# A change to a kernel

A Trainium2 kernel in raw Bass. Each change is traced through the code before it is run; then its result is given, and at the end why.

## The inputs

From the reference program:

~~~python
kernel_name = 'mk_conv_seq_d2_conv_nchw256_r4_748b8f'
~~~

The reference program's inputs, by name, type and shape:

~~~text
x: float32 [4, 64, 32, 32]
L0_conv_W_value: float32 [64, 64]
L0_conv_b_value: float32 [64]
L0_conv_W_off: float32 [64, 64]
L0_conv_b_off: float32 [64]
L0_conv_W_attn: float32 [64, 32]
L0_conv_b_attn: float32 [32]
L0_conv_W_out: float32 [64, 64]
L0_conv_b_out: float32 [64]
L1_conv_move0_bias: float32 [1, 64, 1, 1]
L1_conv_conv_w: float32 [64, 64, 3, 3]
L1_conv_bn_gamma: float32 [64]
L1_conv_bn_beta: float32 [64]
L1_conv_move1_bias: float32 [1, 64, 1, 1]
L1_conv_prelu_a: float32 [64]
L1_conv_move2_bias: float32 [1, 64, 1, 1]
~~~

## The kernel

This version passes the check below. Parts that the changes do not touch are left out, as marked.

~~~python
from contextlib import ExitStack
import numpy as np
import concourse.bass as bass
from concourse import mybir
F32 = mybir.dt.float32
BF16 = mybir.dt.bfloat16
I32 = mybir.dt.int32
ALU = mybir.AluOpType
ACT = mybir.ActivationFunctionType
AX = mybir.AxisListType
B, C, H, W = 4, 64, 32, 32
HEADS, POINTS = 8, 4
HD = C // HEADS
HP = HEADS * POINTS
NQ = H * W
PAIR = 2
G = B // PAIR
P = PAIR * C
YH = 2
RH = H // YH
HALF = RH * W
NCH = HALF // P
TAPS = 4
NT = TAPS * TAPS
ZERO, MINUS, PLUS, OUTER = range(4)
SHIFT = {ZERO: 0, MINUS: -1, PLUS: 1}
PAD = 2
ZONE = 12
ROWS_IN_ORDER = (ZERO, OUTER, MINUS, PLUS)
COLUMNS_IN_ORDER = (ZERO, MINUS, PLUS, OUTER)
ROWS = YH * TAPS
LAST = ROWS * TAPS - 1
FIRST_PAIR = 8
THIRD_FROM = 12
SPREADS = [(t,) for t in range(FIRST_PAIR)] + [(t, t + 1) for t in range(FIRST_PAIR, LAST, 2)]
SWAPPED = [taps[1] for taps in SPREADS if len(taps) == 2]
SUM_FROM = {1: 2, 5: 6, 8: 10, 16: 18, 20: 22, 24: 26}
SUMS_BEHIND = {6: 1, 9: 5, 15: 8, 23: 16, 26: 20, 29: 24}
DVE_COLUMNS = [2] + [0] * (ROWS - 1)
GPSIMD_LINES = (0, 1, 2)
POSITIONS = [(yh, d) for yh in range(YH) for d in (1, 0)]
HATS = [(0, 1, ZERO), (0, 0, ZERO), (0, 0, MINUS), (0, 0, PLUS), (0, 0, OUTER), (0, 1, OUTER), (0, 1, MINUS), (0, 1, PLUS)]
HATS += [(1, 1, ZERO), (1, 1, OUTER), (1, 1, MINUS), (1, 1, PLUS), (1, 0, ZERO), (1, 0, MINUS), (1, 0, PLUS), (1, 0, OUTER)]
DISTANCES = [hat for hat in HATS if hat[2] != OUTER]
VP = H + 2 * PAD
VC = 2 * (W - ZONE + 2 * PAD)
HW = W // 2
CP = W + 2
K = 3
BN_EPS = 1e-5
p_bv, p_bo, p_move0, p_gamma, p_beta, p_move1, p_prelu, p_move2 = range(8)
p_off = 8
p_att = p_off + 2
p_pos = p_att + HP
NPRM = p_pos + W
def constants():
    j = np.arange(W)
    sel = np.zeros((P, G, P), np.float32)
    for g in range(G):
        for i in range(PAIR):
            for h in range(HEADS):
                row = g * C + i * HP + h * POINTS
                at = (i ^ g) * C + h * HD
                sel[row:row + POINTS, g, at:at + HD] = 1.0
    eye = np.eye(C)
    avg = np.block([[eye, eye], [eye, eye]]) * 0.5
    diff = np.block([[eye, -eye], [-eye, eye]]) * 0.5
    rows = [j, -j, [-SHIFT[k] for k in SHIFT], [0.5, 0.0, -0.5], [-1.5, -1.0, -1.5]]
    rows = np.tile(np.concatenate(rows)[None], (P, 1))
    return np.concatenate([rows, sel.reshape(P, G * P), np.eye(P), avg, diff], 1).astype(np.float32)
def bf16_of(v):
    bits = np.asarray(v, np.float32).view(np.uint32)
    return (bits & np.uint32(0xFFFF0000)).view(np.float32)
def positions_in_parts():
    j = np.arange(W)
    left = (np.linspace(0.0, 1.0, W) * W - 0.5 - j).astype(np.float32)
    parts = np.zeros((P, W), np.float32)
    for n in range(3):
        parts[n] = bf16_of(left)
        left = left - parts[n]
    assert not left.any()
    return parts
c_abs, c_neg = 0, W
c_tap = 2 * W
c_mid = c_tap + len(SHIFT)
c_far = c_mid + 3
c_sel = c_far + 3
c_eye = c_sel + G * P
c_avg = c_eye + P
c_dif = c_avg + P
NCONST = c_dif + P
def deformable_attention_then_binary_conv(nc, x, const, w_in, w_out, params, w_conv, w_abs, out):
    ctx = ExitStack()
    with ctx:
        def sb(name, shape, dt=F32):
            return ctx.enter_context(nc.sbuf_tensor(name, shape, dt))
        def sem(name):
            return ctx.enter_context(nc.semaphore(name))
        xs = sb("xs", [P, G, NQ])
        cst = sb("cst", [P, NCONST])
        win = sb("win", [P, 3 * PAIR * HP + P])
        wp = win[:, 0:3 * PAIR * HP].rearrange("p (k n) -> p k n", k=3)
        wv = win[:, 3 * PAIR * HP:]
        wo = sb("wo", [P, P])
        ones = sb("ones", [P, P])
        top_ones = sb("top_ones", [P, P])
        ones_b = sb("ones_b", [P, P], BF16)
        pos_b = sb("pos_b", [P, W], BF16)
        prm = sb("prm", [P, NPRM])
        wcf = sb("wcf", [P, K * K * C])
        wab = sb("wab", [P, K * K * C])
        wcb = sb("wcb", [P, K * K, C], BF16)
        vpad = sb("vpad", [P, G, VP, VC])
        vswap = sb("vswap", [P, G, VP, VC])
        u = sb("u", [P, 2, YH, HALF])
        tab = sb("tab", [P, 4, HALF])
        hat = sb("hat", [P, YH, 2, TAPS, HALF])
        RY = 6
        ays = sb("ays", [P, RY, HALF])
        lsub = sb("lsub", [P, YH, HALF])
        ex = sb("ex", [P, YH, HALF])
        prob = sb("prob", [P, YH, HALF])
        lmax = sb("lmax", [P, YH, HALF // POINTS])
        lsum = sb("lsum", [P, YH, HALF // POINTS])
        lrec = sb("lrec", [P, YH, HALF // POINTS])
        RA, RAP = 3, 6
        a = sb("a", [P, RA, HALF])
        ap = sb("ap", [P, RAP, HALF])
        PR = 12
        prod = sb("prod", [P, PR, G, HALF])
        over_sum = sb("over", [P, 6])
        overt = lsub
        flag = sb("flag", [1, 10])
        flagi = sb("flagi", [1, 1], I32)
        x1 = sb("x1", [P, G, NQ])
        x1n = sb("x1n", [P, HALF])
        sg = sb("sg", [P, G, CP, CP], BF16)
        wabs = sb("wabs", [P, K * K * C])
        bns = sb("bns", [P, G * YH, 6])
        mv = sb("mv", [P, 2])
        st = sb("st", [P, 17])
        spare = prod[:].rearrange("p r g n -> p (r g n)")
        def share(i, n, of=spare):
            return of[:, i * NQ:(i + n) * NQ]
# ... lines 145 to 149 left out
        banks = [ctx.enter_context(nc.psum_tensor(f"banks{i}", [P, G, HALF], F32)) for i in range(4)]
        bank = [banks[i // 2][:, i % 2, :] for i in range(8)]
        ps_w = [banks[0], banks[1], banks[3]]
        NW = len(ps_w)
# ... lines 154 to 158 left out
        SOFTMAX_PARTS = [(0, 0, HALF // 2), (0, HALF // 2, HALF), (1, 0, HALF)]
# ... lines 160 to 211 left out
        s_y = sem("conv_ready")
        s_bns = sem("bn_stats_done")
        s_mv = sem("bn_aggregated")
        s_pair = sem("bn_paired")
        s_st = sem("bn_steps")
        s_sd = sem("bn_root")
        s_k = sem("bn_scale_ready")
        s_shift = sem("bn_shift_steps")
        s_z = sem("z_ready")
        s_r = sem("relu_ready")
        s_q = sem("line_ready")
        s_l = sem("gpsimd_line_ready")
        s_res = sem("result_ready")
        s_done = sem("stored")
        s_ga = sem("g_weights_ready")
        s_gw = sem("g_spread_ready")
        s_gt = sem("g_probs_turned")
        s_gd = sem("g_steps")
        s_gc = sem("g_accumulated")
        s_go = sem("g_projected")
        s_gx = sem("g_x1_ready")
        s_gs = sem("g_signs_ready")
        s_gn = sem("g_x1_placed")
        def chunk(t, g, yh):
            return t[:, g, yh * HALF:(yh + 1) * HALF]
        def chunk_of(images, g, yh):
            src = images[PAIR * g:PAIR * (g + 1)].rearrange("b c h w -> (b c) (h w)")
            return src[:, yh * HALF:(yh + 1) * HALF]
        def rows(ap):
            return ap.rearrange("p (y x) -> p y x", x=W)
        def along(ap, d):
            n = ap.shape[1]
            return ap.unsqueeze(1).to_broadcast([P, RH, n]) if d == 0 else ap.unsqueeze(2).to_broadcast([P, n, W])
        def grouped(ap):
            return ap.rearrange("p (n k) -> p n k", k=POINTS)
        def spread_points(ap):
            return ap.unsqueeze(2).to_broadcast([P, ap.shape[1], POINTS])
        def sel_of(g):
            return cst[:, c_sel + g * P:c_sel + (g + 1) * P]
        def shape_of(t):
            yh, ky, kx = tap_of(t)
            return RH if ky != OUTER else ZONE, W if kx != OUTER else 2 * ZONE
        def size_of(t):
            n_rows, n_columns = shape_of(t)
            return n_rows * n_columns
        def first_row_of(yh, k):
            return RH - ZONE if yh and k == OUTER else 0
        def rows_of(yh, k):
            first = first_row_of(yh, k)
            return slice(first * W, (first + (RH if k != OUTER else ZONE)) * W)
        def both_zones(ap):
            r = rows(ap)
            return bass.AP(r.tensor, r.offset, [r.ap[0], [W, ap.shape[1] // W], [W - ZONE, 2], [1, ZONE]])
        def in_zones(ap):
            return ap.rearrange("p (y s x) -> p y s x", s=2, x=ZONE)
        def v_window(t, g):
            yh, ky, kx = tap_of(t)
            v = vswap if t in SWAPPED else vpad
            n_rows = shape_of(t)[0]
            if ky == OUTER:
                y0 = yh * (H - ZONE + 2 * PAD)
            else:
                y0 = PAD + yh * RH + SHIFT[ky]
            if kx == OUTER:
                return v[:, g, y0:y0 + n_rows, :].rearrange("p g y (s x) -> p g (y s) x", s=2)[:, :, :, 0:ZONE]
            x0 = PAD + SHIFT[kx]
            return v[:, g, y0:y0 + n_rows, x0:x0 + W]
        def values_of(g, yh):
            y0 = PAD + yh * RH
            return vpad[:, g, y0:y0 + RH, PAD:PAD + W]
        def as_window(t, ap):
            return ap.rearrange("p g (n x) -> p g n x", x=W if tap_of(t)[2] != OUTER else ZONE)
        def tap_of(t):
            n, column = divmod(t, TAPS)
            yh, row = divmod(n, TAPS)
            return yh, ROWS_IN_ORDER[row], COLUMNS_IN_ORDER[column]
        def is_gpsimds(t):
            return t % TAPS >= DVE_COLUMNS[t // TAPS]
        def own_index(t):
            return sum(is_gpsimds(k) == is_gpsimds(t) for k in range(t))
        def taps_of(gpsimd):
            return [t for t in range(NT * YH) if is_gpsimds(t) == gpsimd]
        def weights_at(t):
            n = size_of(t)
            return ap[:, own_index(t) % RAP, 0:n] if is_gpsimds(t) else a[:, own_index(t) % RA, 0:n]
        def factors_of(t):
            yh, ky, kx = tap_of(t)
            factor = ays[:, t // TAPS % RY, rows_of(yh, ky)]
            if kx == OUTER:
                first = first_row_of(yh, ky) * 2 * ZONE
                return both_zones(factor), in_zones(hat[:, yh, 0, kx, first:first + size_of(t)]), in_zones(weights_at(t))
            return factor, hat[:, yh, 0, kx, rows_of(yh, ky)], weights_at(t)
        def wait_for_hat(engine, yh, d, k):
            engine.wait_ge(s_hat, HATS.index((yh, d, k)) + 1)
        def products_done(t, g):
            return t + 1 + (g if t == NT * YH - 1 else 0)
        def spread_into(t):
            return ps_w[t % 2 if t < THIRD_FROM else (t - THIRD_FROM + 2) % NW]
        def unit_of(t):
            return ("sum", t) if t in SUM_FROM else ("tap", t)
        def is_swapped(unit):
            return unit[1] in SWAPPED
        def wait_for_sum(engine, t):
            k = list(SUM_FROM).index(t)
            engine.wait_ge(s_s2[k % len(s_s2)], 16 * (k // len(s_s2) + 1))
        TAPS_AFTER = {7: [4], 9: [0, 3], 11: [9, 1], 13: [7], 15: [5, 12], 17: [15], 19: [14, 8], 21: [11], 23: [13],
                      27: [19, 23, 17], 29: [25, 27, 21, 16], 31: [29]}
        TAPS_AT_END = [24, 28, 30, 20, 31]
        UNITS_AFTER = {t: [unit_of(k) for k in TAPS_AFTER[t]] for t in TAPS_AFTER}
        UNITS_AT_END = [unit_of(t) for t in TAPS_AT_END]
        UNITS = [unit for t in UNITS_AFTER for unit in UNITS_AFTER[t]] + UNITS_AT_END
        UPPER_UNITS = sum(unit[1] < NT for unit in UNITS)
        def units_done(unit, g=G - 1):
            at = UNITS.index(unit)
            return at + 1 + (g if at == len(UNITS) - 1 else 0)
        def final_chunk(n):
            yh, k = divmod(n, G)
            return yh, G - 1 - k
        def quadrant(i, g, swapped=False):
            j = i ^ g ^ swapped
            return slice(i * C, (i + 1) * C), slice(j * C, (j + 1) * C)
        block = ctx.enter_context(nc.Block())
        @block.sync
        def _(sp):
            sp.dma_start(prm[:], params).then_inc(s_prm, 16)
            sp.dma_start(chunk(xs, 1, 0), chunk_of(x, 1, 0)).then_inc(s_x[0], 16)
            sp.wait_ge(s_win, 16)
            sp.wait_ge(s_x[0], 32)
            sp.dma_start(cst[:, 0:c_avg], const[:, 0:c_avg]).then_inc(s_cst, 16)
            for g in range(G):
                sp.dma_start(chunk(xs, g, 1), chunk_of(x, g, 1)).then_inc(s_x[1], 16)
            sp.dma_start(wo[:], w_out).then_inc(s_wo, 16)
            sp.dma_start(wcf[:], w_conv).then_inc(s_late, 16)
            sp.dma_start(wab[:], w_abs).then_inc(s_late, 16)
            sp.dma_start(cst[:, c_avg:], const[:, c_avg:]).then_inc(s_late, 16)
            for yh in range(YH):
                sp.wait_ge([s_vp, s_vlow][yh], 2)
                at = slice(yh * VP // YH, (yh + 1) * VP // YH)
                for i in range(PAIR):
                    rows_in, rows_out = quadrant(i, 1)
                    sp.dma_start(vswap[rows_out, :, at], vpad[rows_in, :, at]).then_inc(s_vswap[yh], 16)
            for n in range(G * YH):
                yh, g = final_chunk(n)
                sp.wait_ge(s_res, n + 1)
                if g == 0:
                    sp.dma_start(chunk_of(out, g, yh), chunk(res, g, yh)).then_inc(s_done, 16)
                else:
                    rows_in, rows_out = quadrant(0, g)
                    sp.dma_start(chunk_of(out, g, yh)[rows_in], chunk(res, g, yh)[rows_out]).then_inc(s_done, 16)
            sp.wait_ge(s_done, 16 * (1 + PAIR) * YH)
        @block.tensor
        def _(pe):
            def base_positions(yh, d):
                at = pos_b[:, 0:W] if d == 0 else pos_b[:, yh * RH:(yh + 1) * RH]
                pe.matmul(ps_off[yh][d][:], ones_b[:], along(at, d), start=True, stop=False, skip_group_check=True)
            def offsets(yh, d):
                for g in range(G):
                    mm = pe.matmul(ps_off[yh][d][g * C:(g + 1) * C, :], wp[:, d, :], chunk(xs, g, yh), start=False, stop=True,
                                   skip_group_check=True)
                mm.then_inc(s_off, 1)
            def logits_bias(part):
                yh, first, end = SOFTMAX_PARTS[part]
                pe.matmul(ps_log[part][:, first:end], top_ones[:],
                          prm[:, p_att:p_att + HP].unsqueeze(1).to_broadcast([P, (end - first) // HP, HP]),
                          start=True, stop=False, skip_group_check=True)
            def logits(part, chunks):
                yh, first, end = SOFTMAX_PARTS[part]
                for n in chunks:
                    for g in range(G):
                        at = n * P + g * C
                        q = yh * HALF + n * P
                        mm = pe.matmul(ps_log[part][:, at:at + C], xs[:, g, q:q + P], wp[:, 2, :], start=False,
                                       stop=((n + 1) * P == end and g == G - 1), skip_group_check=True)
                if (n + 1) * P == end:
                    mm.then_inc(s_log, 1)
            def values(yh):
                for g in range(G):
                    for i in range(PAIR):
                        rows_in, rows_out = quadrant(i, g)
                        mm = pe.matmul(ps_v[yh][g][rows_out], wv[rows_in, rows_in], chunk(xs, g, yh)[rows_in], start=True, stop=True)
                mm.then_inc(s_v, 1)
            def turn(yh):
                for n in range(NCH):
                    if n == 0 or (yh == 0 and n == NCH // 2):
                        pe.wait_ge(s_prob, 3 if yh else 1 + n // (NCH // 2))
                    mm = pe.transpose(ps_att[yh][:, n * P:(n + 1) * P], prob[:, yh, n * P:(n + 1) * P], cst[:, c_eye:c_eye + P])
                mm.then_inc(s_att, 1)
            def spread(t):
                pe.wait_ge(s_ap if is_gpsimds(t) else s_a, own_index(t) + 1)
                if t == THIRD_FROM:
                    pe.wait_ge(s_ay, ROWS)
                elif t >= 2:
                    pe.wait_ge(s_p, products_done(t - (2 if t < THIRD_FROM else NW), G - 1))
                for g in range(G):
                    if t < FIRST_PAIR:
                        rows_in = slice(g * C, (g + 1) * C)
                        for i in range(PAIR):
                            rows_out = slice(i * C, (i + 1) * C)
                            mm = pe.matmul(spread_into(t)[rows_out, g, 0:size_of(t)], sel_of(g)[rows_in, rows_out], weights_at(t)[rows_in],
                                           start=True, stop=True)
                        continue
                    for i in range(PAIR):
                        rows_in = slice(g * C + i * HP, g * C + (i + 1) * HP)
                        mm = pe.matmul(spread_into(t)[quadrant(i, g, t in SWAPPED)[1], g, 0:size_of(t)],
                                       sel_of(g)[rows_in, quadrant(i, g)[1]], weights_at(t)[rows_in], start=True, stop=True)
                mm.then_inc(s_w, 1)
            def sum_flag():
                pe.wait_ge(s_ov, 6)
                pe.wait_ge(s_p, products_done(LAST - 1, G - 1))
                pe.matmul(ps_flag[0:1, 0:6], ones[:, 0:1], over_sum[:], start=True, stop=True).then_inc(s_fps, 1)
            def project_image(n, swapped, g, last):
                yh, ky, kx = tap_of(n)
                for i in range(PAIR):
                    rows_in, rows_out = quadrant(i, g, swapped)
                    source, into = prod[rows_in, n % PR, g, 0:size_of(n)], ps_out[g][rows_out, rows_of(yh, ky)]
                    if kx == OUTER:
                        source, into = in_zones(source), both_zones(into)
                    mm = pe.matmul(into, wo[rows_in, rows_in], source, start=False, stop=last, skip_group_check=True)
                return mm
# ... lines 431 to 450 left out
            def convolve_row(yh, ky, first_row, last_row):
                for kx in range(K):
                    y0 = yh * RH + first_row + ky
                    for g in range(G):
                        for i in range(PAIR):
                            rows_in, rows_out = quadrant(i, g)
                            mm = pe.matmul(ps_y[yh][g][rows_out, first_row * W:last_row * W], wcb[rows_in, ky * K + kx, :],
                                           sg[rows_in, g, y0:y0 + last_row - first_row, kx:kx + W], start=(ky == 0 and kx == 0),
                                           stop=(ky == K - 1 and kx == K - 1 and last_row == RH), skip_group_check=True)
                return mm
            def convolve_above(ky):
                convolve_row(0, ky, 0, RH if ky < K - 1 else RH - 1)
            def convolve_rest():
                convolve_row(0, 2, RH - 1, RH).then_inc(s_y, 1)
                for ky in range(K):
                    mm = convolve_row(1, ky, 0, RH)
                mm.then_inc(s_y, 1)
# ... lines 468 to 493 left out
            base_positions(1, 1)
            for taps in SPREADS:
                for t in taps:
                    spread(t)
# ... lines 498 to 511 left out
            sum_flag()
            pe.wait_ge(s_p, products_done(LAST - 2, G - 1))
            pe.wait_ge(s_wc, 1)
            pe.wait_ge(s_sg, 2)
# ... lines 516 to 547 left out
            pe.end_ifs()
            pe.wait_ge(s_p, products_done(NT * YH - 1, G - 1))
            pe.wait_ge(s_f1, 1)
            pe.wait_ge(s_sg, 4)
# ... lines 552 to 560 left out
            def positions(yh, d):
                act.wait_ge(s_off, POSITIONS.index((yh, d)) + 1)
                nc.scalar.activation(u[:, d, yh, :], ps_off[yh][d][:], ACT.Identity, bias=prm[:, p_off + d:p_off + d + 1]).then_inc(s_u, 1)
            def distances(n):
                yh, d, k = DISTANCES[n]
                act.wait_ge(s_u, POSITIONS.index((yh, d)) + 1)
                if n >= 4:
                    before = DISTANCES[n - 4]
                    act.wait_ge(s_hat, HATS.index(before[:2] + (OUTER,) if before[2] == ZERO else before) + 1)
                nc.scalar.activation(tab[:, n % 4], u[:, d, yh, :], ACT.Abs, bias=cst[:, c_tap + k:c_tap + k + 1]).then_inc(s_abs, 1)
# ... lines 571 to 583 left out
            def place_x(g, yh):
                nc.scalar.activation(ps_out[g][:], chunk(xs, g, yh), ACT.Identity).then_inc(s_xin, 1)
# ... lines 586 to 598 left out
            def exponentials(part):
                yh, first, end = SOFTMAX_PARTS[part]
                act.wait_ge(s_sub, part + 1)
                nc.scalar.activation(ex[:, yh, first:end], lsub[:, yh, first:end], ACT.Exp).then_inc(s_exp, 1)
# ... lines 603 to 632 left out
                place_x(g, 0)
            distances(6)
            distances(7)
            hats(8)
            hats(9)
            distances(8)
            hats(10)
            distances(9)
            hats(11)
            distances(10)
            hats(12)
            distances(11)
            hats(13)
            hats(14)
            hats(15)
            for n in range(6):
                over(n)
            nc.scalar.activation(st[:, 16:17], prm[:, p_bo:p_bo + 1], ACT.Identity, bias=prm[:, p_move0:p_move0 + 1]).then_inc(s_mo, 1)
            act.wait_ge(s_acc, UPPER_UNITS)
            nc.scalar.activation(x1n[:], ps_out[1][:], ACT.Identity, bias=prm[:, p_bo:p_bo + 1]).then_inc(s_x1, 1)
            nc.scalar.activation(chunk(x1, 0, 0), ps_out[0][:], ACT.Identity, bias=prm[:, p_bo:p_bo + 1]).then_inc(s_x1, 1)
            act.wait_ge(s_x1, 2)
            for g in reversed(range(G)):
                place_x(g, 1)
            act.wait_ge(s_zero, 3)
            def sign(g, yh, of, bias, done):
                nc.scalar.activation(sg[:, g, 1 + yh * RH:1 + (yh + 1) * RH, 1:1 + W], rows(of), ACT.Sign, bias=bias).then_inc(done, 1)
            act.wait_ge(s_x1, 2)
            sign(1, 0, x1n[:], prm[:, p_move0:p_move0 + 1], s_sg)
            sign(0, 0, chunk(x1, 0, 0), prm[:, p_move0:p_move0 + 1], s_sg)
            for i in range(PAIR):
                rows_in, rows_out = quadrant(i, 1)
                nc.scalar.activation(chunk(x1, 1, 0)[rows_out], x1n[rows_in], ACT.Identity).then_inc(s_x1swap, 1)
            act.wait_ge(s_late, 48)
            nc.scalar.activation(wcb[:], wcf[:].rearrange("p (k c) -> p k c", k=K * K), ACT.Sign).then_inc(s_wc, 1)
            nc.scalar.activation(wabs[:], wab[:], ACT.Abs, accum_out=st[:, 0:1]).then_inc(s_wab, 1)
            act.wait_ge(s_wab, 1)
            nc.scalar.activation(st[:, 1:2], st[:, 0:1], ACT.Identity, scale=1.0 / (K * K * C)).then_inc(s_pre, 1)
            nc.scalar.activation(st[:, 4:5], prm[:, p_beta:p_beta + 1], ACT.Identity, bias=prm[:, p_move1:p_move1 + 1]).then_inc(s_pre, 1)
            nc.scalar.activation(st[:, 5:6], prm[:, p_prelu:p_prelu + 1], ACT.Identity, scale=-1.0, bias=1.0).then_inc(s_pre, 1)
            act.wait_ge(s_pre, 1)
            nc.scalar.activation(st[:, 2:3], st[:, 1:2], ACT.Identity, scale=st[:, 1:2]).then_inc(s_pre, 1)
            nc.scalar.activation(st[:, 3:4], prm[:, p_gamma:p_gamma + 1], ACT.Identity, scale=st[:, 1:2]).then_inc(s_pre, 1)
            act.wait_ge(s_fps, 1)
            nc.scalar.activation(flag[:, 4:10], ps_flag[0:1, 0:6], ACT.Identity, accum_out=flag[:, 0:1]).then_inc(s_f1, 1)
            act.wait_ge(s_mo, 1)
            for g in range(G):
                act.wait_ge(s_acc, units_done(UNITS[-1], g))
                sign(g, 1, ps_out[g][:], st[:, 16:17], s_sg)
            for i in range(PAIR):
                rows_in, rows_out = quadrant(i, 1)
                nc.scalar.activation(chunk(x1, 1, 1)[rows_out], ps_out[1][rows_in], ACT.Identity,
                                     bias=prm[rows_in, p_bo:p_bo + 1]).then_inc(s_x1swap, 1)
            act.wait_ge(s_flag, 1)
            beyond = act.value_load(flagi[0:1, 0:1], min_val=0, max_val=1)
            with act.If(beyond > 0):
                for n in range(G * YH):
                    yh, g = divmod(n, G)
                    act.wait_ge(s_gx, n + 1)
                    sign(g, yh, chunk(gacc, g, yh), prm[:, p_move0:p_move0 + 1], s_gs)
            act.end_ifs()
            nc.scalar.activation(st[:, 14:15], ones[:, 0:1], ACT.Sqrt)
            act.wait_ge(s_st, 3)
            nc.scalar.activation(st[:, 8:9], st[:, 7:8], ACT.Sqrt).then_inc(s_sd, 1)
            nc.scalar.activation(st[:, 15:16], st[:, 9:10], ACT.Identity, scale=-1.0).then_inc(s_shift, 1)
            act.wait_ge(s_k, 1)
            act.wait_ge(s_shift, 1)
            nc.scalar.activation(st[:, 12:13], st[:, 15:16], ACT.Identity, scale=st[:, 10:11], bias=st[:, 4:5]).then_inc(s_shift, 1)
            act.wait_ge(s_shift, 2)
            nc.scalar.activation(st[:, 13:14], st[:, 12:13], ACT.Identity, scale=prm[:, p_prelu:p_prelu + 1],
                                 bias=prm[:, p_move2:p_move2 + 1]).then_inc(s_shift, 1)
            act.wait_ge(s_shift, 3)
            for n in range(G * YH):
                yh, g = final_chunk(n)
                act.wait_ge(s_z, n + 1)
                nc.scalar.activation(chunk(zr, g, yh), chunk(zz, g, yh), ACT.Relu, bias=st[:, 12:13]).then_inc(s_r, 1)
                if n not in GPSIMD_LINES:
                    nc.scalar.activation(chunk(zq, g, yh), chunk(zz, g, yh), ACT.Identity, bias=st[:, 13:14],
                                         scale=prm[:, p_prelu:p_prelu + 1]).then_inc(s_q, 1)
            for n in range(G * YH):
                yh, g = final_chunk(n)
                if g == 1:
                    rows_in, rows_out = quadrant(1, g)
                    act.wait_ge(s_res, n + 1)
                    act.dma_start(chunk_of(out, g, yh)[rows_in], chunk(res, g, yh)[rows_out]).then_inc(s_done, 16)
        @block.gpsimd
        def _(pool):
            pool.memset(ones[:], 1.0).then_inc(s_zero, 1)
            pool.memset(vpad[:].rearrange("p g y x -> p (g y x)"), 0.0).then_inc(s_zero, 1)
            pool.memset(sg[:].rearrange("p g y x -> p (g y x)"), 0.0).then_inc(s_zero, 1)
            def weight(t):
                yh, ky, kx = tap_of(t)
                j = own_index(t)
                pool.wait_ge(s_ay, t // TAPS + 1)
                wait_for_hat(pool, yh, 0, kx)
                if j >= RAP:
                    pool.wait_ge(s_w, taps_of(True)[j - RAP] + 1)
                factor, near, into = factors_of(t)
                pool.tensor_tensor(into, factor, near, ALU.mult).then_inc(s_ap, 1)
            def sum_products(into):
                more = SUM_FROM[into]
                pool.wait_ge(s_p, products_done(more, G - 1))
                k = list(SUM_FROM).index(into)
                pool.dma_start(prod[:, into % PR, :, 0:size_of(into)], prod[:, more % PR, :, 0:size_of(more)],
                               accum_op=ALU.add).then_inc(s_s2[k % len(s_s2)], 16)
            weight(2)
            weight(3)
            for t in range(TAPS, NT * YH):
                weight(t)
                if t in SUMS_BEHIND:
                    sum_products(SUMS_BEHIND[t])
                if t == 6:
                    pool.wait_ge(s_rec, 3)
                    pool.tensor_tensor(grouped(prob[:, 1, :]), grouped(ex[:, 1, :]), spread_points(lrec[:, 1, :]),
                                       ALU.mult).then_inc(s_prob, 1)
            pool.wait_ge(s_shift, 3)
            for n in GPSIMD_LINES:
                yh, g = final_chunk(n)
                pool.wait_ge(s_z, n + 1)
                pool.tensor_scalar(chunk(zq, g, yh), chunk(zz, g, yh), prm[:, p_prelu:p_prelu + 1], st[:, 13:14], ALU.mult,
                                   ALU.add).then_inc(s_l, 1)
        @block.vector
        def _(dve):
            def softmax_max(part):
                yh, first, end = SOFTMAX_PARTS[part]
                dve.wait_ge(s_log, part + 1)
                nc.vector.tensor_reduce(lmax[:, yh, first // POINTS:end // POINTS], grouped(ps_log[part][:, first:end]), AX.X,
                                        ALU.max).then_inc(s_max, 1)
            def softmax_sub(part):
                yh, first, end = SOFTMAX_PARTS[part]
                dve.wait_ge(s_max, part + 1)
                nc.vector.tensor_tensor(grouped(lsub[:, yh, first:end]), grouped(ps_log[part][:, first:end]),
                                        spread_points(lmax[:, yh, first // POINTS:end // POINTS]), ALU.subtract).then_inc(s_sub, 1)
            def softmax_sum(part):
                yh, first, end = SOFTMAX_PARTS[part]
                dve.wait_ge(s_exp, part + 1)
                nc.vector.tensor_reduce(lsum[:, yh, first // POINTS:end // POINTS], grouped(ex[:, yh, first:end]), AX.X,
                                        ALU.add).then_inc(s_sum, 1)
            def softmax_recip(part):
                yh, first, end = SOFTMAX_PARTS[part]
                at = slice(first // POINTS, end // POINTS)
                dve.wait_ge(s_sum, part + 1)
                nc.vector.reciprocal(lrec[:, yh, at], lsum[:, yh, at]).then_inc(s_rec, 1)
            def softmax_scale(part):
                yh, first, end = SOFTMAX_PARTS[part]
                dve.wait_ge(s_rec, part + 1)
                nc.vector.tensor_tensor(grouped(prob[:, yh, first:end]), grouped(ex[:, yh, first:end]),
                                        spread_points(lrec[:, yh, first // POINTS:end // POINTS]), ALU.mult).then_inc(s_prob, 1)
            def store_upper_values():
                dve.wait_ge(s_zero, 2)
                dve.wait_ge(s_v, 1)
                for g in range(G):
                    nc.vector.tensor_scalar(values_of(g, 0), rows(ps_v[0][g][:]), prm[:, p_bv:p_bv + 1], None,
                                            ALU.add).then_inc(s_vp, 1)
            def attend(n):
                yh, row = divmod(n, TAPS)
                dve.wait_ge(s_att, yh + 1)
                if n >= RY:
                    dve.wait_ge(s_ap, sum(TAPS - c for c in DVE_COLUMNS[:n - RY + 1]))
                ky = ROWS_IN_ORDER[row]
                at = rows_of(yh, ky)
                wait_for_hat(dve, yh, 1, ky)
                nc.vector.tensor_tensor(ays[:, n % RY, at], ps_att[yh][:, at], hat[:, yh, 1, ky, at], ALU.mult).then_inc(s_ay, 1)
            def weight(t):
                yh, ky, kx = tap_of(t)
                i = own_index(t)
                dve.wait_ge(s_ay, t // TAPS + 1)
                wait_for_hat(dve, yh, 0, kx)
                if i >= RA:
                    dve.wait_ge(s_w, taps_of(False)[i - RA] + 1)
                factor, near, into = factors_of(t)
                nc.vector.tensor_tensor(into, factor, near, ALU.mult).then_inc(s_a, 1)
            def product(t):
                yh, ky, kx = tap_of(t)
                if yh == 0 and ky == PLUS:
                    dve.wait_ge(s_vlow, 2)
                if t in SWAPPED:
                    for half in range(YH if yh or ky == PLUS else 1):
                        dve.wait_ge(s_vswap[half], 16 * PAIR)
                if t >= PR:
                    old = t - PR
                    if old in SUM_FROM.values():
                        wait_for_sum(dve, [into for into in SUM_FROM if SUM_FROM[into] == old][0])
                    else:
                        dve.wait_ge(s_acc, units_done(unit_of(old)))
                dve.wait_ge(s_w, t + 1)
                both = slice(0, G)
                for g in ([both] if t < NT * YH - 1 else [slice(g, g + 1) for g in range(G)]):
                    n = size_of(t)
                    nc.vector.tensor_tensor(as_window(t, prod[:, t % PR, g, 0:n]), as_window(t, spread_into(t)[:, g, 0:n]),
                                            v_window(t, g), ALU.mult).then_inc(s_p, 1)
            def residual_of(yh, g, of, done):
                nc.vector.scalar_tensor_tensor(out=chunk(gacc, g, yh), in0=of[:], scalar=prm[:, p_bo:p_bo + 1],
                                               in1=chunk(xs, g, yh), op0=ALU.add, op1=ALU.add).then_inc(done, 1)
            nc.vector.memset(top_ones[:], 0.0).then_inc(s_top, 1)
            dve.wait_ge(s_top, 1)
            nc.vector.memset(top_ones[0:1, :], 1.0).then_inc(s_top, 1)
            nc.vector.memset(ones_b[:], 1.0).then_inc(s_top, 1)
            dve.wait_ge(s_prm, 16)
            nc.vector.tensor_copy(pos_b[:], prm[:, p_pos:p_pos + W]).then_inc(s_pos, 1)
            for part in range(2):
                softmax_max(part)
                softmax_sub(part)
            for part in range(2):
                softmax_sum(part)
                softmax_recip(part)
            for part in range(2):
                softmax_scale(part)
            store_upper_values()
            attend(0)
            weight(0)
            weight(1)
            softmax_max(2)
            ROW_AFTER = [0, 3, 6, 7, 9, 9, 9]
            for t in range(NT * YH):
                product(t)
                if t == 0:
                    softmax_sub(2)
                if t == 2:
                    softmax_sum(2)
                    softmax_recip(2)
                for n in range(1, ROWS):
                    if ROW_AFTER[n - 1] == t:
                        attend(n)
            dve.wait_ge(s_f1, 1)
            nc.vector.tensor_scalar(flagi[:], flag[:, 0:1], 0.0, None, ALU.is_gt).then_inc(s_flag, 1)
            dve.wait_ge(s_sg, G + 1)
            nc.vector.tensor_scalar(chunk(x1, 0, 1), ps_out[0][:], prm[:, p_bo:p_bo + 1], None, ALU.add).then_inc(s_x1low, 1)
            dve.wait_ge(s_flag, 1)
            beyond = dve.value_load(flagi[0:1, 0:1], min_val=0, max_val=1)
            with dve.If(beyond > 0):
                dve.wait_ge(s_gt, 1)
                for yh in range(YH):
                    nc.vector.tensor_copy(gatt[:, yh * HALF:(yh + 1) * HALF], ps_gatt[yh][:]).then_inc(s_gd, 1)
                    for d in range(2):
                        at = cst[:, c_abs:c_abs + W] if d == 0 else cst[:, c_abs + yh * RH:c_abs + (yh + 1) * RH]
                        nc.vector.tensor_tensor(rows(gxy[:, d, yh * HALF:(yh + 1) * HALF]), rows(u[:, d, yh, :]), along(at, d),
                                                ALU.add).then_inc(s_gd, 1)
                nc.vector.memset(gacc[:].rearrange("p g n -> p (g n)"), 0.0).then_inc(s_gd, 1)
                def general_hat(axis, key, times, into, base, done):
                    dve.wait_ge(s_gd, base)
                    nc.vector.tensor_scalar(gt[:, 0, :], gxy[:, axis, :], cst[:, bass.ds(c_neg + key, 1)], 1.0, ALU.add,
                                            ALU.add).then_inc(s_gd, 1)
                    dve.wait_ge(s_gd, base + 1)
                    nc.vector.tensor_scalar(gt[:, 1, :], gt[:, 0, :], -1.0, 2.0, ALU.mult, ALU.add).then_inc(s_gd, 1)
                    dve.wait_ge(s_gd, base + 2)
                    nc.vector.tensor_tensor(gt[:, 0, :], gt[:, 0, :], gt[:, 1, :], ALU.min).then_inc(s_gd, 1)
                    dve.wait_ge(s_gd, base + 3)
                    nc.vector.scalar_tensor_tensor(out=into, in0=gt[:, 0, :], scalar=0.0, in1=times, op0=ALU.max,
                                                   op1=ALU.mult).then_inc(done, 1)
                SETUP, PER_Y, PER_X = 7, 4, 3 + G * YH
                with dve.Fori(0, H) as key_y:
                    at_y = SETUP + key_y * (PER_Y + PER_X * W)
                    general_hat(1, key_y, gatt, gay, at_y, s_gd)
                    for half in range(2):
                        with dve.Fori(0, HW) as key_x:
                            at_x = at_y + PER_Y + PER_X * HW * half + PER_X * key_x
                            general_hat(0, half * HW + key_x, gay, ga, at_x, s_ga)
                            dve.wait_ge(s_gw, W * key_y + half * HW + 1 + key_x)
                            for g in range(G):
                                first = PAD * VC + PAD + half * HW
                                value = vpad[:, g].rearrange("p y x -> p (y x)")[:, bass.ds(key_y * VC + key_x + first, 1)]
                                for yh in range(YH):
                                    nc.vector.scalar_tensor_tensor(out=chunk(gacc, g, yh), in0=ps_gw[yh][g][:], scalar=value,
                                                                   in1=chunk(gacc, g, yh), op0=ALU.mult,
                                                                   op1=ALU.add).then_inc(s_gd, 1)
                dve.wait_ge(s_gd, SETUP + H * (PER_Y + PER_X * W))
                dve.sem_inc(s_gc, 1)
                dve.wait_ge(s_go, 1)
                dve.wait_ge(s_sg, 4)
                for yh in range(YH):
                    for g in range(G):
                        residual_of(yh, g, ps_gout[yh][g], s_gx)
                dve.wait_ge(s_gx, 4)
                dve.wait_ge(s_x1low, 1)
                dve.wait_ge(s_x1swap, 4)
                nc.vector.tensor_copy(x1[:, 0, :], gacc[:, 0, :]).then_inc(s_gn, 1)
                for i in range(PAIR):
                    rows_in, rows_out = quadrant(i, 1)
                    nc.vector.tensor_copy(x1[rows_out, 1, :], gacc[rows_in, 1, :]).then_inc(s_gn, 1)
                dve.wait_ge(s_gn, 3)
            dve.end_ifs()
            for n in range(G * YH):
                yh, g = divmod(n, G)
                dve.wait_ge(s_y, yh + 1)
                nc.vector.bn_stats(bns[:, n, :], ps_y[yh][g][:]).then_inc(s_bns, 1)
            dve.wait_ge(s_bns, G * YH)
            nc.vector.bn_aggr(mv[:], bns[:].rearrange("p n s -> p (n s)")).then_inc(s_mv, 1)
            dve.wait_ge(s_pair, 1)
            nc.vector.tensor_copy(st[:, 9:12], ps_pair[:, 0:3]).then_inc(s_st, 1)
            dve.wait_ge(s_st, 1)
            dve.wait_ge(s_pre, 5)
            nc.vector.scalar_tensor_tensor(out=st[:, 6:7], in0=st[:, 11:12], scalar=st[:, 11:12], in1=st[:, 10:11], op0=ALU.mult,
                                           op1=ALU.add).then_inc(s_st, 1)
            dve.wait_ge(s_st, 2)
            nc.vector.tensor_scalar(st[:, 7:8], st[:, 6:7], st[:, 2:3], BN_EPS, ALU.mult, ALU.add).then_inc(s_st, 1)
            dve.wait_ge(s_sd, 1)
            nc.vector.reciprocal(st[:, 6:7], st[:, 8:9]).then_inc(s_st, 1)
            dve.wait_ge(s_st, 4)
            nc.vector.scalar_tensor_tensor(out=st[:, 8:9], in0=st[:, 6:7], scalar=st[:, 6:7], in1=st[:, 7:8], op0=ALU.mult,
                                           op1=ALU.mult).then_inc(s_st, 1)
            dve.wait_ge(s_st, 5)
            nc.vector.tensor_scalar(st[:, 11:12], st[:, 8:9], -0.5, 1.5, ALU.mult, ALU.add).then_inc(s_st, 1)
            dve.wait_ge(s_st, 6)
            nc.vector.scalar_tensor_tensor(out=st[:, 10:11], in0=st[:, 11:12], scalar=st[:, 6:7], in1=st[:, 3:4], op0=ALU.mult,
                                           op1=ALU.mult).then_inc(s_k, 1)
            def scaled(n):
                yh, g = final_chunk(n)
                if n == 0:
                    dve.wait_ge(s_k, 1)
                    dve.wait_ge(s_x1low, 1)
                    dve.wait_ge(s_x1swap, 4)
                nc.vector.scalar_tensor_tensor(out=chunk(zz, g, yh), in0=ps_y[yh][g][:], scalar=st[:, 10:11], in1=chunk(x1, g, yh),
                                               op0=ALU.mult, op1=ALU.add).then_inc(s_z, 1)
            def prelu(n):
                yh, g = final_chunk(n)
                dve.wait_ge(s_r, n + 1)
                if n in GPSIMD_LINES:
                    dve.wait_ge(s_l, GPSIMD_LINES.index(n) + 1)
                else:
                    dve.wait_ge(s_q, n + 1 - len(GPSIMD_LINES))
                nc.vector.scalar_tensor_tensor(out=chunk(res, g, yh), in0=chunk(zr, g, yh), scalar=st[:, 5:6], in1=chunk(zq, g, yh),
                                               op0=ALU.mult, op1=ALU.add).then_inc(s_res, 1)
# ... lines 956 to 963 left out
def kernel(**inputs):
    import concourse.bacc as _bacc
    from concourse.bass_utils import run_bass_kernel_spmd as _run
    def get(name):
        return np.ascontiguousarray(inputs[name])
    def blocks(w):
        out = np.zeros((P, w.shape[1] * PAIR), w.dtype)
        for i in range(PAIR):
            out[i * w.shape[0]:(i + 1) * w.shape[0], i * w.shape[1]:(i + 1) * w.shape[1]] = w
        return out
# ... lines 974 to 978 left out
    arrays = {
# ... lines 980 to 983 left out
        "params": np.concatenate([np.tile(np.stack(params, 1), (PAIR, 1)), np.tile(get("L0_conv_b_off").reshape(HP, 2), (B, 1)),
                                  np.tile(get("L0_conv_b_attn").reshape(1, HP), (P, 1)), positions_in_parts()], 1),
        "w_conv": np.tile(conv_w.transpose(1, 2, 3, 0).reshape(C, K * K * C), (PAIR, 1)),
        "w_abs": np.tile(conv_w.reshape(C, C * K * K), (PAIR, 1)),
# ... lines 988 to 990 left out
    args = [nc.dram_tensor(n, v.shape, F32, kind="ExternalInput").ap() for n, v in arrays.items()]
    args.append(nc.dram_tensor("out_dram", (B, C, H, W), F32, kind="ExternalOutput").ap())
# ... lines 993 to 996 left out
~~~

## The check

Each version is built for the chip and then run in the instruction-level simulator with its race detector on. The run must end, and the outputs must be finite and agree with the reference within bounds. A version can fail by a data race, a semaphore race, a deadlock, NaN or inf, wrong values, a read of memory that it has not written, or a refusal by the build. The simulator fills memory that was never written with NaN and refuses most reads of bytes that still belong to an earlier tile.

## Change 1, to the kernel above

~~~diff
--- before.py
+++ after.py
@@ -30,12 +30,12 @@
 COLUMNS_IN_ORDER = (ZERO, MINUS, PLUS, OUTER)
 ROWS = YH * TAPS
 LAST = ROWS * TAPS - 1
-FIRST_PAIR = 8
+FIRST_PAIR = 12
 THIRD_FROM = 12
-SPREADS = [(t,) for t in range(FIRST_PAIR)] + [(t, t + 1) for t in range(FIRST_PAIR, LAST, 2)]
+SPREADS = [(t,) for t in range(FIRST_PAIR)] + [(t, t + 1) for t in range(FIRST_PAIR, LAST - 1, 2)] + [(LAST - 1,), (LAST,)]
 SWAPPED = [taps[1] for taps in SPREADS if len(taps) == 2]
-SUM_FROM = {1: 2, 5: 6, 8: 10, 16: 18, 20: 22, 24: 26}
-SUMS_BEHIND = {6: 1, 9: 5, 15: 8, 23: 16, 26: 20, 29: 24}
+SUM_FROM = {0: 1, 4: 6, 8: 10, 12: 14, 16: 18, 20: 22, 24: 26}
+SUMS_BEHIND = {3: 0, 10: 4, 15: 8, 19: 12, 23: 16, 27: 20, 30: 24}
 DVE_COLUMNS = [2] + [0] * (ROWS - 1)
 GPSIMD_LINES = (0, 1, 2)
 POSITIONS = [(yh, d) for yh in range(YH) for d in (1, 0)]
@@ -314,9 +314,9 @@
         def wait_for_sum(engine, t):
             k = list(SUM_FROM).index(t)
             engine.wait_ge(s_s2[k % len(s_s2)], 16 * (k // len(s_s2) + 1))
-        TAPS_AFTER = {7: [4], 9: [0, 3], 11: [9, 1], 13: [7], 15: [5, 12], 17: [15], 19: [14, 8], 21: [11], 23: [13],
-                      27: [19, 23, 17], 29: [25, 27, 21, 16], 31: [29]}
-        TAPS_AT_END = [24, 28, 30, 20, 31]
+        TAPS_AFTER = {6: [2], 7: [3], 8: [5], 9: [0], 10: [7], 11: [9], 13: [11], 15: [4, 13], 17: [8], 19: [15, 12],
+                      25: [19, 21], 27: [17, 23, 16], 29: [25, 27], 30: [20], 31: [29]}
+        TAPS_AT_END = [28, 30, 24, 31]
         UNITS_AFTER = {t: [unit_of(k) for k in TAPS_AFTER[t]] for t in TAPS_AFTER}
         UNITS_AT_END = [unit_of(t) for t in TAPS_AT_END]
         UNITS = [unit for t in UNITS_AFTER for unit in UNITS_AFTER[t]] + UNITS_AT_END
@@ -735,9 +735,7 @@
                 k = list(SUM_FROM).index(into)
                 pool.dma_start(prod[:, into % PR, :, 0:size_of(into)], prod[:, more % PR, :, 0:size_of(more)],
                                accum_op=ALU.add).then_inc(s_s2[k % len(s_s2)], 16)
-            weight(2)
-            weight(3)
-            for t in range(TAPS, NT * YH):
+            for t in range(DVE_COLUMNS[0], NT * YH):
                 weight(t)
                 if t in SUMS_BEHIND:
                     sum_products(SUMS_BEHIND[t])
@@ -843,7 +841,7 @@
             weight(0)
             weight(1)
             softmax_max(2)
-            ROW_AFTER = [0, 3, 6, 7, 9, 9, 9]
+            ROW_AFTER = [1, 3, 6, 8, 9, 9, 9]
             for t in range(NT * YH):
                 product(t)
                 if t == 0:
~~~

### Trace

1. Hunks in order.
   - `FIRST_PAIR` goes 8 → 12. `SPREADS` ends with singles (30,) and (31,). This alters `SWAPPED`, the PE spread form and the choice of `vswap` or `vpad`.
   - `SUM_FROM` and `SUMS_BEHIND` now hold seven sums. They touch `prod` slots, `s_s2` and the Pool queue.
   - `TAPS_AFTER` and `TAPS_AT_END` reorder the projections. They touch `s_acc`, `ps_out` and `UPPER_UNITS`.
   - The Pool loop starts at `DVE_COLUMNS[0]` = 2.
   - `ROW_AFTER` moves attend(1) from 0 to 1 and attend(4) from 7 to 8.

2. Spread groups. Singles are 0..11, then `range(12, 30, 2)` gives (12,13)..(28,29), then 30 and 31. All 32 taps appear once. `SWAPPED` = 13,15,..,29. The `UNITS_AFTER` keys 6,7,8,9,10,11,13,..,29,30,31 are each the last tap of a group, as the old keys were. How the loop consumes them is left out.

3. Do taps 8..11 get right values in the 64-row form? `sel_of(g)[rows_in, rows_out]` takes all 64 rows of g and column block i. `sel` is nonzero there only for the image with `i ^ g` equal to that block. Every output row is therefore written with the unswapped arrangement, and g picks a separate bank. `v_window` uses `vpad` for them, which matches. Taps 30 and 31 take the 32-row form with `t in SWAPPED` false, so output block and selector columns agree.

4. Who writes the values before the first read? Taps 9 and 11 lie in row MINUS of the upper half. Their `y0` = 1 and 16 rows end at 16, inside the upper stored rows 2..17 plus zeroed padding. Tap 13 is the first user of `vswap`. It has ky PLUS, so it waits for both `s_vswap` halves at 32. Tap 31 now reads the lower rows of `vpad`, and DVE passed `s_vlow` ≥ 2 at tap 12. That read is covered.

5. PSUM reuse in spreads. `THIRD_FROM` stays 12. Spread 12 goes to banks[3] after `s_ay` ≥ 8. Spread 13 goes to banks[0] after product 10, its previous user. Spread 14 goes to banks[1] after product 11. Spreads 30 and 31 still use banks[3] and banks[0], after products 27 and 28. `sum_flag` waits for product 30, and the following PE wait is for product 29; neither mapping changes.

6. Coverage of the units. Upper units are 2,3,5,0(+1),7,9,11,4(+6),13,8(+10),15,12(+14): sixteen taps in 12 units. Lower units are 19,21,17,23,16(+18),25,27,20(+22),29,28,30,24(+26),31: sixteen taps. The upper units all come first, so `UPPER_UNITS` = 12 is the s_acc value at which the upper half is whole. No tap is lost or doubled.

7. Shapes of sums. 0/1, 8/10, 12/14, 16/18 and 24/26 are 512 wide. 4/6 and 20/22 are rows of OUTER with 12·32 = 384. Each pair shares its row, and both members are unswapped, so the one projection window and quadrant are right for both.

8. Slot reuse in `prod`, PR = 12. Product 12 waits for unit sum 0 (s_acc 4, issued after spread 9). Product 13 waits for the DMA of sum 0, which reads slot 1. Product 14 waits for tap 2. Product 16 waits for sum 4 (s_acc 8, after spread 15). Product 18 waits for DMA 4, 22 for DMA 8, 24 for unit sum 12, 26 for DMA 12, 28 for unit sum 16 (after 27), 30 for DMA 16, and 31 for tap 19 (after 25). Every overwritten slot has its reader awaited.

9. Does that form a cycle with the spreads? Spread t from 13 on needs product t−3. Product 16 needs units after 15, and is needed by spread 19. Product 20 needs the unit after 17, needed by spread 23. Product 24 needs the unit after 19, needed by 27. Product 28 needs the unit after 27, needed by 31. All edges point back.

10. Pool queue. After weight(3), sum 0 waits for `s_p` ≥ 2; product 1 needs only DVE weights 0 and 1. After weight(10), sum 4 waits for 7. After weight(15), sum 8 waits for 11; after 19, 15; after 23, 19; after 27, 23; after 30, 27. Product 26 needs spread 26, whose weight precedes, and DMA 12, issued behind 19. The PE units that need a sum follow: sum 0 at 9, sum 4 at 15, sum 8 at 17, sum 12 at 19, sum 16 at 27, sum 20 at 30, sum 24 at the end. For sum 20 at key 30, Pool must have issued the DMA behind weight(27). Weight(31) needs `s_w` ≥ 26, long given. No wait points forward.

11. Can seven sums confuse `s_s2`? The Trainium skill's DMA page warns that two DMAs in flight on one semaphore can fill each other's count. The list's length is left out. With three semaphores, sum 12 reuses sum 0's: it is issued at `s_p` ≥ 15, and product 13 waited for sum 0. Sum 16 follows product 18, which waited for sum 4. Sum 20 follows product 22, which waited for sum 8. Sum 24 follows product 26, which waited for sum 12. The PE waits for sums 4, 8 and 12 also precede spreads 18, 22 and 26. Longer lists separate reuse further. With two, the old sums 1 and 8 would overlap, since sum 8 needs product 10 only while both waits for sum 1 come later; that makes two implausible in the passing code.

12. Rows. Weight(4) needs attend(1), now after product 1, which depends only on weights 0 and 1. Weight(16) needs attend(4), now after product 8; spread 8 needs only weight(8) and product 6. Rows 5..7 remain after product 9, before spread 12's `s_ay` wait. Attend(6) and attend(7) wait for `s_ap` 2 and 6, Pool weights to tap 7. `turn(1)` needs `s_prob` 3 from Pool behind weight(6), and softmax 2 still completes after product 2. Its place among the spreads is left out.

13. Accumulator handover. ACT waits for `s_acc` ≥ 12 (unit 12 at key 19), evacuates both banks, waits for `s_x1` ≥ 2, then places the lower x. The first lower unit is at key 25, so the gap is fine in order; `project`'s own wait is left out. The first upper unit moves from key 7 to key 6, and the wait before `place_x(g, 0)` is also left out. The last unit is still 31 with `units_done(…, g)` giving 25 and 26.

14. Forecast: the counts regenerate from the tables and every printed wait closes. The riskiest new access is product 13 overwriting slot 1 under the sum 0 DMA, closed by `wait_for_sum` on `old in SUM_FROM.values()`. Remaining doubt sits in the omitted spread loop, where a fixed tap or `FIRST_PAIR` could place `turn(1)` too late. A pass is expected.

Verdict before the run: it passes the check (chance of passing: 80 in 100).

### Result

The version passed the check. It also gave the right result on a Trainium2 chip.

## Why change 1 passed

A near version deadlocked:

~~~text
DeadlockException: Deadlock detected!
simulate(): machine quiescent with 27 timeline(s) still parked — deadlock:
  core 0 I-1079: parked on SemWait { wait: SyncWait { sync_type: semaphore, id: 129, ant_name: Some("spread_ready"), wait_mode: sem_ge_imm, wait_value: Some(11), wait_reg: None }, receive_overhead_ns: 7 }
  core 0 I-221: parked on SemWait { wait: SyncWait { sync_type: semaphore, id: 131, ant_name: Some("sums_ready0"), wait_mode: sem_ge_imm, wait_value: Some(16), wait_reg: None }, receive_overhead_ns: 29 }
[cut]
~~~

From that version to this one:

~~~diff
--- before.py
+++ after.py
@@ -736,7 +736,5 @@
                 pool.dma_start(prod[:, into % PR, :, 0:size_of(into)], prod[:, more % PR, :, 0:size_of(more)],
                                accum_op=ALU.add).then_inc(s_s2[k % len(s_s2)], 16)
-            weight(2)
-            weight(3)
-            for t in range(TAPS, NT * YH):
+            for t in range(DVE_COLUMNS[0], NT * YH):
                 weight(t)
                 if t in SUMS_BEHIND:
~~~

The easiest place to break is the first sum. `SUMS_BEHIND` holds `3: 0`, and only the loop body tests `if t in SUMS_BEHIND`. Here `for t in range(DVE_COLUMNS[0], NT * YH)` starts at 2, so trip 3 issues `sum_products(0)`, which waits for `s_p` ≥ 2 and adds slot 1 into slot 0.

The near version called `weight(2)` and `weight(3)` by hand and looped from `TAPS` = 4. Key 3 was never tested, so that DMA was never issued. Sum 0 has k = 0, and its wait is for 16 on `s_s2[0]`. That is the message's `sums_ready0` ≥ 16, likely I-221, the PE at unit ("sum", 0) behind spread 9. Spread 10 then never comes, and `spread_ready` ≥ 11 is likely DVE's `dve.wait_ge(s_w, t + 1)` in product 10, I-1079. Pool would also stop behind weight(15), where sum 8 needs `s_p` ≥ 11 and only 10 products exist.

The kernel before the change was safe with the split form because its first `SUMS_BEHIND` key was 6.

The deciding rule comes from the code: a wait needs an increment that is really issued. Later reuse is ordered too: product 12 waits for `s_acc` ≥ 4, and product 13 waits for sum 0's DMA before it overwrites slot 1.

The trace in hindsight. The forecast was right. Step 10 decided it: it placed sum 0 after weight(3), at `s_p` ≥ 2, which is the issue the near version lacked. Step 8 added the slot reuse, and step 6's 12 upper units and the last unit's counts of 25 and 26 in step 13 (25 units in all) recount correctly. The hunk that moved the loop start got no test of its own; step 10 used its effect without saying that key 3 depends on it. Steps 2, 12 and 13 left the spread loop, `turn(1)` and the `place_x(g, 0)` wait to unprinted lines, and step 11 inferred the length of `s_s2`. The pass shows that none of these stops or corrupts the simulated run, but it does not give the list's length.

To carry over. When a table keyed by loop index gains an earlier key, check that the loop testing it really visits that key, and that peeled iterations do not skip the DMA whose semaphore other engines await.
